# A change to a kernel

A Trainium2 kernel in raw Bass. Each change is traced through the code before it is run; then its result is given, and at the end why.

## The inputs

The reference program's inputs, by name, type and shape:

~~~text
x: float32 [6250, 128]
src: int32 [100000]
dst: int32 [100000]
edge_attr_128: float32 [100000, 128]
edge_type_8: int32 [100000]
L0_gnn_W: float32 [128, 128]
L0_gnn_b: float32 [128]
L0_gnn_We: float32 [128, 128]
L0_gnn_be: float32 [128]
L1_gnn_q_w: float32 [128, 128]
L1_gnn_q_b: float32 [128]
L1_gnn_k_w: float32 [128, 128]
L1_gnn_v_w: float32 [128, 128]
L1_gnn_out_w: float32 [128, 128]
L1_gnn_out_b: float32 [128]
L1_gnn_g1: float32 [128]
L1_gnn_b1: float32 [128]
L1_gnn_lin1_w: float32 [512, 128]
L1_gnn_lin1_b: float32 [512]
L1_gnn_lin2_w: float32 [128, 512]
L1_gnn_lin2_b: float32 [128]
L1_gnn_g2: float32 [128]
L1_gnn_b2: float32 [128]
L2_gnn_W1: float32 [8, 128, 256]
L2_gnn_root1: float32 [128, 256]
L2_gnn_b1: float32 [256]
L2_gnn_W2: float32 [8, 256, 128]
L2_gnn_root2: float32 [256, 128]
L2_gnn_b2: float32 [128]
L3_gnn_Wq: float32 [128, 128]
L3_gnn_bq: float32 [128]
L3_gnn_Wk: float32 [128, 128]
L3_gnn_bk: float32 [128]
L3_gnn_Wv: float32 [128, 128]
L3_gnn_bv: float32 [128]
L3_gnn_Wskip: float32 [128, 128]
L3_gnn_bskip: float32 [128]
L3_gnn_Wgate: float32 [256, 128]
L3_gnn_Wfuse: float32 [128, 128]
~~~

## The kernel

This version passes the check below. Parts that the changes do not touch are left out, as marked.

~~~python
from contextlib import ExitStack
import concourse.bass as bass
from concourse import mybir
P = 128
D = 128
N = 6250
E = 100000
NW = 50
NP = NW * P
REST = N - (N // P) * P
LASTW = N // P
T = 832
TB = 7
TA = TB * P
# ... lines 15 to 17 left out
S = 16
NS = T // S
HID = 256
FF = 512
MOST = (E + (NW - 1) * (P - 1)) // P
# ... lines 23 to 30 left out
class Chain:
    def __init__(self, eng, sem):
        self.eng, self.sem, self.n = eng, sem, 0
    def step(self, ins):
        ins.then_inc(self.sem, 1)
# ... lines 36 to 50 left out
def windows_of(nc, g, engine, first, count=4, at=TA, top=NW - 1):
    _, values = nc.values_load_multi_w_load_instructions(
        g.rows[0:1, bass.ds(first + at, count)], engines=(engine,), min_val=0, max_val=top,
        skip_runtime_bounds_check_because="tile_tables clamps every entry to this range")
    return values
# ... lines 56 to 64 left out
class Stage:
# ... lines 66 to 71 left out
    def sb(self, name, shape, dt=F32):
        return self.ctx.enter_context(self.nc.sbuf_tensor(f"{self.name}_{name}", shape, dt))
    def ps(self, name, shape=(P, 512), dt=F32):
        return self.ctx.enter_context(self.nc.psum_tensor(f"{self.name}_{name}", list(shape), dt))
def survey(nc, g, sem, a):
# ... lines 77 to 79 left out
    with Stage(nc, "sv") as st:
# ... lines 81 to 87 left out
        first = st.sb("first", [P, NW + 1])
# ... lines 89 to 100 left out
        pf, ps = st.ps("pf"), st.ps("ps")
# ... lines 102 to 107 left out
        with nc.Block() as block:
            @block.sync
            def _(sp):
# ... lines 111 to 118 left out
                sp.dma_start(g.x[0:REST, LASTW * D:(LASTW + 1) * D], a["x"][LASTW * P:N, :]).then_inc(x_in, 16)
# ... lines 120 to 127 left out
            def _(pool):
                nc.gpsimd.iota(g.iota_i[:, :], [[1, P]], base=0, channel_multiplier=0).then_inc(made, 1)
                nc.gpsimd.iota(g.tile_i[:, :], [[P, TB]], base=0, channel_multiplier=1).then_inc(made, 1)
# ... lines 131 to 257 left out
def tables(nc, g, sem, a, early, scratch):
# ... lines 259 to 261 left out
    K = NW // 5
# ... lines 263 to 269 left out
    with Stage(nc, "tb") as st:
# ... lines 271 to 280 left out
        ps = st.ps("ps")
# ... lines 282 to 294 left out
        with nc.Block() as block:
            @block.sync
            def _(sp):
# ... lines 298 to 304 left out
                sp.dma_start(g.rows[:, :], g.rows_d).then_inc(out, 16)
# ... lines 306 to 312 left out
                sp.dma_start(view(g.keys_d.tensor, P + T * P, [[P, 1], [1, P]]), pads[:, :]).then_inc(kept, 16)
# ... lines 314 to 337 left out
            def _(act):
# ... lines 339 to 350 left out
                for b in range(B8):
                    bank = pt[b % 2]
                    act.wait_ge(turned, b + 1)
                    if b == TB - 1:
                        nc.scalar.copy(g.late_src[:, :], bank[:, 0:P])
                        nc.scalar.copy(g.late[:, :, :].rearrange("p k e -> p (k e)"), bank[:, P:3 * P]).then_inc(taken, 1)
                    else:
                        bs = slice(min(b, TB - 1) * P, (min(b, TB - 1) + 1) * P)
                        nc.scalar.copy(g.src_i[:, bs], bank[:, 0:P])
                        nc.scalar.copy(g.dloc[:, bs], bank[:, P:2 * P])
# ... lines 361 to 371 left out
            def _(pe):
                for i in range(GR):
                    pe.wait_ge(built, 2 * (i + 1))
                    for k in range(W):
                        mm = nc.tensor.matmul(ps[:, 0:NW], low[:, i % 2, :, k], high[:, i % 2, :, k],
                                              start=(i == 0 and k == 0), stop=(i == GR - 1 and k == W - 1))
                    mm.then_inc(counted, 1)
# ... lines 379 to 388 left out
            def _(dve):
# ... lines 390 to 392 left out
                nc.vector.tensor_copy(lows[:, :, :], g.iota[0:EP, :].unsqueeze(2).broadcast_to([EP, P, W]))
                c.step(nc.vector.tensor_copy(highs[:, :, :], g.iota[0:EP, 0:NW].unsqueeze(2).broadcast_to([EP, NW, W])))
# ... lines 395 to 398 left out
                for i in range(GR):
# ... lines 400 to 409 left out
                    if i == LAY:
# ... lines 411 to 417 left out
                        c.step(nc.vector.scalar_tensor_tensor(ok[:, TB, :], g.iota[:, :], g.off[:, 0:1], ok[:, TB, :],
# ... lines 419 to 447 left out
def make_masks(nc, g, dve, c):
    key, least, edge, edgei, ends, mask = g.key, g.least, g.edge, g.edgei, g.ends, g.mask
    nc.vector.memset(least[:, :], 100.0 * FAR)
    nc.vector.memset(key[T - (TB - 1) * P:, TB - 1, :], -1.0)
# ... lines 452 to 466 left out
def store_masks(g, act):
# ... lines 468 to 471 left out
    for b in range(TB):
        n = min(P, T - b * P)
# ... lines 474 to 476 left out
def sort_edges(nc, g, sem, src, dst, etype, attr):
    LO, HI = P, NW
    S = 4
    with Stage(nc, "so") as st:
# ... lines 481 to 486 left out
        before = st.sb("before", [EP, EP])
        pay_s, idx_s = st.sb("pay_s", [EP, S, 4], I32), st.sb("idx_s", [EP, S], I32)
        frow = st.sb("frow", [EP, S, D])
        ps, pb = st.ps("ps"), st.ps("pb")
        pld, numbered, counted, mm, placed, staged, passed, out = (
# ... lines 492 to 495 left out
        with nc.Block() as block:
# ... lines 497 to 517 left out
            def _(dve):
                with dve.If(dve.value_load(g.unsorted[0:1, 0:1], min_val=0, max_val=E) > 0):
                    c = Chain(dve, placed)
                    nc.vector.memset(ones[:, :], 1.0)
                    c.step(nc.vector.tensor_scalar(before[:, :], g.iota[0:EP, 0:EP], g.tile_f[0:EP, 0:1], None, ALU.is_gt))
# ... lines 523 to 526 left out
                    for turn in range(2):
                        bins = (LO, HI)[turn]
                        if turn:
                            dve.wait_ge(pld, 64)
                        col = pay[:, :, 1]
                        if turn == 0:
# ... lines 533 to 537 left out
                        first = c.n
                        with dve.Fori(0, bins) as b:
                            c.n = first + b
                            c.step(nc.vector.tensor_scalar(mask[:, :], digit[:, :], g.iota[0:EP, bass.ds(b, 1)], None,
                                                           ALU.is_equal, ALU.add, accum_out=count[:, bass.ds(b, 1)]))
                        c.n = first + bins
                        nc.vector.engine_nop().then_inc(counted, 1)
                        dve.wait_ge(mm, turn + 1)
# ... lines 546 to 550 left out
                        first = c.n
                        with dve.Fori(0, bins) as b:
                            c.n = first + 4 * b
                            c.step(nc.vector.tensor_scalar(mask[:, :], digit[:, :], g.iota[0:EP, bass.ds(b, 1)], None,
# ... lines 555 to 559 left out
                        c.n = first + 4 * bins
# ... lines 561 to 566 left out
            def _(pe):
                with pe.If(pe.value_load(g.unsorted[0:1, 0:1], min_val=0, max_val=E) > 0):
                    for turn in range(2):
                        pe.wait_ge(counted, turn + 1)
                        nc.tensor.matmul(ps[0:EP, 0:P], before[:, :], count[:, :], start=True, stop=True)
                        nc.tensor.matmul(pb[0:EP, 0:P], g.ones[0:EP, 0:EP], count[:, :],
                                         start=True, stop=True).then_inc(mm, 1)
            @block.gpsimd
            def _(pool):
                with pool.If(pool.value_load(g.unsorted[0:1, 0:1], min_val=0, max_val=E) > 0):
                    nc.gpsimd.iota(pay[:, :, 3:4], [[1, EC], [0, 1]], base=0, channel_multiplier=EC).then_inc(staged, 1)
                    def stage(i, s):
                        nc.gpsimd.tensor_copy(idx_s[:, s:s + 1], posi[:, bass.ds(i * S + s, 1)]).then_inc(staged, 1)
                    for turn in range(2):
                        pool.wait_ge(numbered, turn + 1)
                        with pool.Fori(0, EC // S) as i:
# ... lines 583 to 586 left out
                            pool.wait_ge(staged, 2 * turn * EC + 2 * S * (i + 1) + 1)
                            pool.nop(nofuse=True)
                            for s in range(S):
                                pool.indirect_dma_start(g.pass_d[turn],
                                                        bass.IndirectOffsetOnAxis(idx_s[:, s:s + 1], 0),
                                                        pay_s[:, s, :], None).then_inc(sent[turn][s], 16)
                            for s in range(S):
                                pool.wait_ge(sent[turn][s], 16 * (i + 1))
# ... lines 595 to 608 left out
class Nodes:
    EACH = 5
    def __init__(self, nc, g, sem, st, name, weights, biases, transposed, scale, queries):
# ... lines 612 to 623 left out
        self.loads = 3 + sum(b is not None for b in biases)
    def window(self, engine, k):
        return window_of(self.nc, self.g, engine, k)
    def x_of(self, v):
        return self.g.x[:, bass.ds(v * D, D)]
# ... lines 629 to 634 left out
    def load(self, sp):
        for k in range(3):
            sp.dma_start(self.w[:, k * D:(k + 1) * D], self.weights[k]).then_inc(self.ld, 16)
            if self.biases[k] is not None:
                sp.dma_start(self.bias[:, k * D:(k + 1) * D], self.biases[k].partition_broadcast(P)).then_inc(self.ld, 16)
    def prepare(self, dve):
# ... lines 641 to 643 left out
        for k in range(3):
            if self.biases[k] is None:
# ... lines 646 to 650 left out
    def keep(self, sp, k):
        first = k - self.EACH + 1
        sp.wait_ge(self.joined, k + 1)
        sp.dma_start(self.g.late_d[:, first * 2 * D:(k + 1) * 2 * D],
                     self.pairs[:, k // self.EACH % 2, :, :, :].rearrange("p w k f -> p (w k f)")).then_inc(self.kept, 16)
    def store(self, sp, k):
        v = self.window(mybir.EngineType.SP, k)
        sp.wait_ge(self.biased, k + 1)
        sp.dma_start(self.g.pair_d[bass.ds(v * P, P), :], self.vk[:, :]).then_inc(self.stored, 16)
# ... lines 660 to 662 left out
    def stats(self, act, k):
        nc = self.nc
        v = self.window(mybir.EngineType.Activation, k)
        act.nop(nofuse=True)
        nc.scalar.activation(self.junk[:, :], self.x_of(v), ACT.Identity,
# ... lines 668 to 672 left out
        nc.scalar.activation(self.junk[:, :], self.x_of(v), ACT.Square, bias=self.less[:, :],
# ... lines 674 to 677 left out
    def scales(self, dve, k):
        nc = self.nc
        dve.wait_ge(self.rooted, k + 1)
        nc.vector.reciprocal(self.rstd[:, :], self.rstd[:, :]).then_inc(self.scaled, 1)
        dve.wait_ge(self.scaled, 2 * k + 1)
        nc.vector.tensor_tensor(self.shift[:, :], self.less[:, :], self.rstd[:, :], ALU.mult).then_inc(self.scaled, 1)
    def join(self, dve, k):
        v = self.window(mybir.EngineType.DVE, k)
        dve.wait_ge(self.normed, k + 1)
        if k >= 2 * self.EACH:
            dve.wait_ge(self.kept, 16 * (k // self.EACH - 1))
        self.nc.vector.tensor_tensor(self.both_of(k), self.x_of(v), self.h_of(k), ALU.add).then_inc(self.joined, 1)
    def norm(self, act, k):
        v = self.window(mybir.EngineType.Activation, k)
        act.wait_ge(self.scaled, 2 * k + 2)
        if k >= 2 * self.EACH:
            act.wait_ge(self.kept, 16 * (k // self.EACH - 1))
        act.nop(nofuse=True)
        self.nc.scalar.activation(self.h_of(k), self.x_of(v), ACT.Relu, bias=self.shift[:, :],
                                  scale=self.rstd[:, :]).then_inc(self.normed, 1)
    def turn(self, pe, k):
        pe.wait_ge(self.normed, k + 1)
        if k >= 1:
            pe.wait_ge(self.moved, k)
        self.nc.tensor.transpose(self.pt[:, 0:D], self.h_of(k), self.g.ident[:, :]).then_inc(self.turned, 1)
    def move(self, act, k):
        act.wait_ge(self.turned, k + 1)
        if k >= 1:
            act.wait_ge(self.projected, k)
        self.nc.scalar.copy(self.ht[:, :], self.pt[:, 0:D]).then_inc(self.moved, 1)
    def project(self, pe, k, first=False):
        pe.wait_ge(self.moved, k + 1)
        if not first:
            pe.wait_ge(self.biased, k)
            pe.wait_ge(self.queried, k)
        self.nc.tensor.matmul(self.po[:, 0:3 * D], self.ht[:, :], self.w[:, :], start=True, stop=True) \
            .then_inc(self.projected, 1)
    def add_bias(self, dve, k, first=False):
        v = self.window(mybir.EngineType.DVE, k)
        dve.wait_ge(self.projected, k + 1)
        self.nc.vector.tensor_tensor(self.query_of(v), self.po[:, 2 * D:3 * D], self.bias[:, 2 * D:],
                                     ALU.add).then_inc(self.queried, 1)
        if not first:
            dve.wait_ge(self.stored, 16 * k)
# ... lines 722 to 756 stand in the diff
                act.wait_ge(nodes.ready, 1)
                for k in range(NW):
# ... lines 759 to 823 stand in the diff
    G = 4
    B = 4
    H = 8
    N1 = T // R
    W0 = 2 * D + RELS
    WARM = 6
    acc, table = g.acc0, g.node_d
    DVE_, ACT_, SP_ = mybir.EngineType.DVE, mybir.EngineType.Activation, mybir.EngineType.SP
    with Stage(nc, "l0e") as st:
        rows = st.sb("rows", [P, R, 2 * D])
        sel = st.sb("sel", [P, 2, G, P])
        narrow = st.sb("narrow", [P, 2, P, G], BF16)
        numbers, dloc16 = st.sb("numbers", [P, P, G], BF16), st.sb("dloc16", [P, T], BF16)
        of_rel = st.sb("of_rel", [P, 2, G, RELS])
        w0, b0 = st.sb("w0", [P, 2, D]), st.sb("b0", [P, 2, D])
        w1, bq = st.sb("w1", [P, 3 * D]), st.sb("bq", [P, D])
        deg, both, part, more, has = (st.sb("deg", [P, 1]), st.sb("both", [P, 2]), st.sb("part", [P, 2]), st.sb("more", [P, 1]),
                                      st.sb("has", [P, 1]))
        ndst, eps = st.sb("ndst", [P, 1]), st.sb("eps", [P, 1])
        zz = st.sb("z", [P, 4, D])
        z, zt, wraw = zz[:, 0:2, :], zz[:, 2:4, :], zz[:, :, :].rearrange("p k f -> p (k f)")
        total, less, var = st.sb("total", [P, 1]), st.sb("less", [P, 1]), st.sb("var", [P, 1])
        rstd, shift = st.sb("rstd", [P, 1]), st.sb("shift", [P, 1])
        junk, hc, ht = st.sb("junk", [P, D]), st.sb("hc", [P, D]), st.sb("ht", [P, D])
        vk, prod = st.sb("vk", [P, 2 * D]), st.sb("prod", [P, D])
        ps = [st.ps(f"ps{b}") for b in range(B)]
        pzt, pz, ph, pv = st.ps("pzt"), st.ps("pz"), st.ps("ph"), st.ps("pv")
        gathered = [sem(f"l0e_g{r}") for r in range(R)]
        loaded = [sem(f"l0e_a{r}") for r in range(R)]
        (chosen, widened, summed, added, ld, dv, turned_w, ready, degreed, degreed_step, rooted0, scaled0, mixed, biased0, turned0, moved0,
         multiplied0, x_done, squared, rooted, scaled, normed, turned, moved, projected, queried, halved, multiplied,
         scored, x_kept, ht_kept, stored) = (
            sem("l0e_" + k) for k in (
                "chosen", "widened", "summed", "added", "ld", "dv", "turnw", "ready", "degreed", "dstep", "root0", "scaled0", "mixed", "biased0",
                "turned0", "moved0", "mult0", "x_done", "squared", "rooted", "scaled", "normed", "turned", "moved",
                "projected", "queried", "vk", "multiplied", "scored", "x_kept", "ht_kept", "stored"))
        def here(k):
            return 0 <= k < NW
        def reach(eng, one, value):
            if value > 0:
                eng.wait_ge(one, value)
        def cols(v, n=D):
            return bass.ds(v * n, n)
        with nc.Block() as block:
            @block.gpsimd
            def _(pool):
                for t in range(T):
                    if t >= R and t % G == 0:
                        pool.wait_ge(summed, t - R + G)
                    pool.indirect_dma_start(rows[:, t % R, 0:D], None, table,
                                            bass.IndirectOffsetOnAxis(g.src_i[:, t:t + 1], 0)).then_inc(gathered[t % R], 16)
            @block.sync
            def _(sp):
# ... lines 877 to 886 left out
                def store(k):
                    if here(k):
                        v = window_of(nc, g, SP_, k)
                        sp.wait_ge(halved, k + 1)
                        sp.dma_start(g.pair_d[bass.ds(v * P, P), :], vk[:, :]).then_inc(stored, 16)
                def steps(features):
                    def rows_of(i):
                        first = windows_of(nc, g, SP_, R * i, R, 0, E - P)
                        for r in range(R):
                            e0 = first[r]
                            reach(sp, summed, R * (i - 1) + r + 1)
                            sp.dma_start(rows[:, r, D:2 * D], features[bass.ds(e0, P), :]).then_inc(loaded[r], 16)
                            if r == 8:
                                keep_turned(i - 6)
                                store(i - 6)
# ... lines 902 to 917 left out
                for i in range(N1, N1 + 4):
                    keep_turned(i - 6)
                    store(i - 6)
# ... lines 921 to 925 left out
            def _(act):
                def widen(n, b):
                    act.wait_ge(chosen, n + 1)
                    reach(act, summed, G * (n - 1))
                    nc.scalar.copy(sel[:, b, :, :], narrow[:, b, :, :].rearrange("p n t -> p t n")).then_inc(widened, 1)
# ... lines 931 to 968 left out
                def move(k):
                    act.wait_ge(turned, k + 1)
                    reach(act, projected, k)
                    reach(act, ht_kept, 16 * k)
                    nc.scalar.copy(ht[:, :], ph[:, 0:D]).then_inc(moved, 1)
                def steps(i, tiles=True, more=True):
# ... lines 975 to 984 left out
                    if here(i - 5):
                        move(i - 5)
# ... lines 987 to 1005 left out
            def _(pe):
                def tile(i, r):
                    if r % G == 0:
                        pe.wait_ge(widened, 4 * i + r // G + 1)
                    reach(pe, added, R * i + r - B + 1)
                    pe.wait_ge(gathered[r], 16 * (i + 1))
                    pe.wait_ge(loaded[r], 16 * (i + 1))
                    nc.tensor.matmul(ps[r % B][:, 0:2 * D], sel[:, r // G % 2, r % G, :], rows[:, r, :], start=True, stop=True)
                    nc.tensor.matmul(ps[r % B][:, 2 * D:W0], sel[:, r // G % 2, r % G, :], of_rel[:, r // G % 2, r % G, :],
                                     start=True, stop=True).then_inc(summed, 1)
# ... lines 1016 to 1026 left out
                def turn(k):
                    pe.wait_ge(normed, k + 1)
                    reach(pe, moved, k)
                    nc.tensor.transpose(ph[:, 0:D], hc[:, :], g.ident[:, :]).then_inc(turned, 1)
                def project(k):
                    pe.wait_ge(moved, k + 1)
                    reach(pe, queried, k)
                    reach(pe, halved, k)
                    nc.tensor.matmul(pv[:, 0:3 * D], ht[:, :], w1[:, :], start=True, stop=True).then_inc(projected, 1)
                def steps(i, tiles=True):
                    for r in range(R):
# ... lines 1038 to 1041 left out
                        if r == 8:
                            if here(i - 4):
                                multiply_sums(i - 4)
                            if here(i - 5):
                                turn(i - 5)
                        if r == 12 and here(i - 5):
                            project(i - 5)
                steps(0)
                pe.wait_ge(ld, 128)
                for k in range(3):
                    mm = nc.tensor.transpose(pv[:, k * D:(k + 1) * D], wraw[:, k * D:(k + 1) * D], g.ident[:, :])
                mm.then_inc(turned_w, 1)
# ... lines 1054 to 1063 left out
            def _(dve):
                c = Chain(dve, dv)
                def add(t, s, w):
                    dve.wait_ge(summed, t + 1)
                    reach(dve, added, t)
                    one = acc[:, bass.ds(w * W0, W0)]
                    nc.vector.tensor_tensor(one, one, ps[s][:, 0:W0], ALU.add).then_inc(added, 1)
                def choose(n, b):
# ... lines 1072 to 1075 left out
                    reach(dve, summed, G * (n - 1))
                    nc.vector.tensor_tensor(
                        of_rel[:, b, :, :], g.rel[:, bass.ds(G * n, G)].unsqueeze(2).broadcast_to([P, G, RELS]),
                        g.iota[:, 0:RELS].unsqueeze(1).broadcast_to([P, G, RELS]), ALU.is_equal).then_inc(chosen, 1)
                held = {}
                def look_ahead(t0):
                    held["ws"] = windows_of(nc, g, DVE_, t0)
# ... lines 1083 to 1113 left out
                def scales(k):
                    dve.wait_ge(rooted, k + 1)
                    nc.vector.reciprocal(rstd[:, :], rstd[:, :]).then_inc(scaled, 1)
                    dve.wait_ge(scaled, 2 * k + 1)
                    nc.vector.tensor_tensor(shift[:, :], less[:, :], rstd[:, :], ALU.mult).then_inc(scaled, 1)
# ... lines 1119 to 1130 left out
                def ranked(i):
                    if i >= 5 and i - 3 < NW:
                        return windows_of(nc, g, DVE_, i - 5, 4, 2 * TA)[0:3]
                    return [window_of(nc, g, DVE_, i - k) if here(i - k) else None for k in (5, 4, 3)]
                def steps(i, tiles=True, more=True):
                    v5, v4, v3 = held["ranks"]
                    for q in range(R // G):
                        if tiles:
                            group(R * i + (q - 1) * G)
                        if tiles and (more or q < 3):
                            choose(4 * i + q + 1, (q + 1) % 2)
                        if tiles:
                            look_ahead(R * i + q * G)
                        if q == 1:
                            held["ranks"] = ranked(i + 1)
                        if q == 0 and here(i - 5):
                            scales(i - 5)
# ... lines 1148 to 1155 left out
                nc.vector.tensor_copy(numbers[:, :, :], g.iota[:, :].unsqueeze(2).broadcast_to([P, P, G]))
                c.step(nc.vector.tensor_copy(dloc16[:, :], g.dloc[:, 0:T]))
# ... lines 1158 to 1182 left out
                group(T - G)
                for i in range(N1, N1 + 3):
                    steps(i, tiles=False)
def after_first(nc, g, sem):
    W0 = 2 * D + RELS
    acc3 = g.acc0[:, :].rearrange("p (w f) -> p w f", f=W0)
    with Stage(nc, "l0b") as st:
        pc = st.ps("pc")
        dv, restored, lined = (sem("l0b_" + k) for k in ("dv", "restored", "lined"))
        with nc.Block() as block:
            @block.tensor
            def _(pe):
                pe.wait_ge(restored, 1)
                nc.tensor.matmul(pc[:, 0:NS], g.ones[0:1, :], g.dloc[0:1, 0:T:S], start=True, stop=True).then_inc(lined, 1)
            @block.vector
            def _(dve):
                c = Chain(dve, dv)
                late = slice((TB - 1) * P, TB * P)
                nc.vector.tensor_copy(g.dloc[:, late], g.late[:, 0, :]).then_inc(restored, 1)
                nc.vector.tensor_reduce(g.deg[:, :], acc3[:, :, 2 * D:], X, ALU.add)
                nc.vector.tensor_copy(g.src_i[:, late], g.late_src[:, :])
                c.step(nc.vector.tensor_copy(g.rel[:, late], g.late[:, 1, :]))
# ... lines 1205 to 1209 left out
class Outputs:
    H = 2
    AW = D + H
    EACH = NW + 2
    FEW = 3
    LOADS = -(-NW // FEW) + 1
    def __init__(self, nc, g, sem, st, a, out, acc):
# ... lines 1217 to 1228 left out
        self.landed = [sem(f"l3o_landed{b}") for b in range(2)]
# ... lines 1230 to 1247 left out
    def wait_landed(self, eng, k):
        j = self.place(k)[0]
        eng.wait_ge(self.landed[j % 2], 16 * (j // 2 + 1 + (j == self.LOADS - 1)))
    def fetch(self, sp, j):
        if j >= 2:
            sp.wait_ge(self.done, self.FEW * (j - 1))
        if j < self.LOADS - 1:
            first, n = j * self.FEW, min(self.FEW, NW - j * self.FEW)
            sp.dma_start(self.pairs[j % 2][:, 0:n, :, :].rearrange("p w k f -> p (w k f)"),
                         self.g.late_d[:, first * 2 * D:(first + n) * 2 * D]).then_inc(self.landed[j % 2], 16)
            return
        for i in range(2):
            at = self.window_rank(sp, i)
            sp.dma_start(self.pairs[j % 2][:, i, :, :].rearrange("p k f -> p (k f)"),
                         self.g.late_d[:, bass.ds(at * 2 * D, 2 * D)]).then_inc(self.landed[j % 2], 16)
# ... lines 1263 to 1267 left out
    def store(self, sp, k):
        if k == 0:
            sp.wait_ge(self.clamped, 1)
        if k < NW:
            v = windows_of(self.nc, self.g, mybir.EngineType.SP, k + P // 2, count=1, at=2 * TA, top=LASTW - 1)[0]
            sp.wait_ge(self.done, k + 1)
            sp.dma_start(self.out[bass.ds(v * P, P), :], self.res[:, k % 2, :]).then_inc(self.sent[k % 2], 16)
            return
        if k == NW:
            for one in self.sent:
                sp.wait_ge(one, 16 * (NW // 2))
        v = LASTW - 1 + k - NW
        rows = min(P, N - v * P)
        sp.wait_ge(self.done, k + 1)
        sp.dma_start(self.out[v * P:v * P + rows, :], self.res[0:rows, k % 2, :]).then_inc(self.sent[k % 2], 16)
# ... lines 1283 to 1285 left out
    def share(self, act, k):
# ... lines 1287 to 1291 left out
        for h in range(self.H):
            at = h * (D // self.H)
            act.nop(nofuse=True)
            ins = nc.scalar.activation(self.z[:, at:at + D // self.H], self.acc[:, self.part(v, at, D // self.H)],
                                       ACT.Copy, scale=self.den[:, h:h + 1])
        ins.then_inc(self.evened, 1)
    def part(self, v, at, n):
        return bass.ds(v * self.AW + at, n) if not isinstance(v, int) else slice(v * self.AW + at, v * self.AW + at + n)
    def move(self, act, k):
        act.wait_ge(self.turned, k + 1)
        if k >= 1:
            act.wait_ge(self.gated, k)
        self.nc.scalar.copy(self.ht[:, :], self.po[:, 0:D]).then_inc(self.moved, 1)
# ... lines 1305 to 1313 left out
    def turn(self, pe, k):
        self.wait_landed(pe, k)
        if k >= 1:
            pe.wait_ge(self.acted, k)
        self.nc.tensor.transpose(self.po[:, 0:D], self.h_of(k), self.g.ident[:, :]).then_inc(self.turned, 1)
# ... lines 1319 to 1362 left out
def attention_edges(nc, g, sem, name, heads, queries, first, acc, aw, outputs=None):
    HD = D // heads
    G = 4
    GS = S // G
    R = 48
    RG = R // G
    V = 4
    own = 2 * heads if first else heads
    late = outputs is not None
# ... lines 1372 to 1374 left out
    with Stage(nc, name) as st:
        o = outputs(st) if late else None
        rows = g.xh[:, 0:R * 2 * D].rearrange("p (r f) -> p r f", f=2 * D)
# ... lines 1378 to 1380 left out
        sel = st.sb("sel", [P, V, G, P])
# ... lines 1382 to 1394 left out
        join = st.sb("join", [P, 2, P])
# ... lines 1396 to 1406 left out
        ps = [st.ps(f"ps{b}") for b in range(NB)]
        pw = [st.ps(f"pw{b}") for b in range(2)]
        px = [pw[b][:, 0:2 * P].rearrange("p (k s h) -> p k s h", k=2, h=HS) for b in range(2)]
        gathered = [sem(f"{name}_g{r}") for r in range(RG)]
# ... lines 1411 to 1421 left out
        with nc.Block() as block:
            @block.gpsimd
            def _(pool):
                for t in range(MOST):
                    n = t // G
                    if t >= R and t % G == 0:
                        pool.wait_ge(weighted, n - RG + 1)
                    pool.indirect_dma_start(rows[:, t % R, :], None, g.pair_d,
                                            bass.IndirectOffsetOnAxis(g.src_i[:, t:t + 1], 0)).then_inc(gathered[n % RG], 16)
# ... lines 1431 to 1459 left out
            def _(pe):
                held = {}
                def look_up(n):
# ... lines 1463 to 1468 left out
                    for i in range(G):
                        mm = nc.tensor.matmul(pq[n % 2][:, i * D:(i + 1) * D], wide[:, n // GS % 2, n % GS * G + i, :],
                                              queries[:, bass.ds(ws[i] * D, D)], start=True, stop=True)
                    mm.then_inc(looked, 1)
# ... lines 1473 to 1490 left out
                def turn_weights(b):
# ... lines 1492 to 1494 left out
                    mm = nc.tensor.transpose(px[b % 2][:, 0, :, :].rearrange("p s h -> p (s h)"), ex[:, :], g.ident[:, :])
                    if first:
                        pe.wait_ge(firsts, b + 1)
                        mm = nc.tensor.transpose(px[b % 2][:, 1, :, :].rearrange("p s h -> p (s h)"), mf[:, :], g.ident[:, :])
                    mm.then_inc(ex_turned, 1)
# ... lines 1500 to 1507 left out
                def sum_up(t):
                    n = t // G
                    if t % G == 0:
                        pe.wait_ge(weighted, n + 1)
                        pe.wait_ge(beside, n + 1)
                        pe.wait_ge(sel_made, n + 1)
                    if t >= TB3 * NB and t % TB3 == 0:
                        pe.wait_ge(added, t - TB3 * (NB - 1))
                    nc.tensor.matmul(slot(t), sel[:, n % V, t % G, :], ve[:, n % V, t % G, :],
                                     start=True, stop=True).then_inc(summed, 1)
# ... lines 1518 to 1569 left out
            def _(act):
# ... lines 1571 to 1595 left out
                def widen_choice(n):
                    act.wait_ge(chosen, n + 1)
                    if n >= V:
                        act.wait_ge(summed, G * (n - V + 1))
                    nc.scalar.copy(sel[:, n % V, :, :], narrow[:, n % 2, :, :].rearrange("p n t -> p t n")).then_inc(sel_made, 1)
                def put_beside(n):
                    b = n // GS
                    act.wait_ge(taken, b + 1)
                    if n >= V:
                        act.wait_ge(summed, G * (n - V + 1))
                    k = n % GS * G
                    if first:
                        ins = nc.scalar.copy(ve[:, n % V, :, D:].rearrange("p i (k h) -> p i k h", k=2),
                                             weights[:, b % 2, :, k:k + G, :].rearrange("p k i h -> p i k h"))
                    else:
                        ins = nc.scalar.copy(ve[:, n % V, :, D:], weights[:, b % 2, 0, k:k + G, 0:heads])
                    ins.then_inc(beside, 1)
# ... lines 1613 to 1646 left out
            def _(dve):
                windows = {}
# ... lines 1649 to 1654 left out
                def choose(n):
                    if n >= 2:
                        dve.wait_ge(sel_made, n - 1)
# ... lines 1658 to 1660 left out
                def product(n):
                    r = n % RG * G
                    dve.wait_ge(gathered[n % RG], 16 * (G * (n // RG) + min(G, MOST - n * G)))
# ... lines 1664 to 1666 left out
                    nc.vector.tensor_tensor(prod[:, n % 2, :, :], pq[n % 2][:, :].rearrange("p (s f) -> p s f", f=D),
                                            rows[:, r:r + G, D:], ALU.mult).then_inc(used, 1)
# ... lines 1669 to 1720 left out
                def take_top(b):
# ... lines 1722 to 1727 left out
                    nc.vector.tensor_tensor(top[:, :], join[:, 0, :], join[:, 1, :], ALU.max).then_inc(topped, 1)
# ... lines 1729 to 1748 left out
                def scale_lead(b):
# ... lines 1750 to 1752 left out
                    if b >= 1:
                        dve.wait_ge(added, S * b)
# ... lines 1755 to 1759 left out
                def weigh(n):
                    k, r = n % GS * G, n % RG * G
                    dve.wait_ge(taken, n // GS + 1)
                    if n >= V:
                        dve.wait_ge(summed, G * (n - V + 1))
# ... lines 1765 to 1768 left out
                def add(t):
                    if t not in windows:
                        ws = windows_of(nc, g, mybir.EngineType.DVE, t)
                        windows.update({t + i: ws[i] for i in range(G)})
                    w = windows.pop(t)
                    dve.wait_ge(summed, min(T, t // TB3 * TB3 + TB3))
                    if t % S == 0:
                        dve.wait_ge(scaled, 2 * (t // S) + 2)
                    if t >= 1:
                        dve.wait_ge(added, t)
                    part = acc[:, bass.ds(w * aw, aw)]
                    nc.vector.tensor_tensor(part, part, slot(t), ALU.add).then_inc(added, 1)
# ... lines 1781 to 1785 left out
                nc.vector.tensor_copy(numbers[:, :, :], g.iota[:, :].unsqueeze(2).broadcast_to([P, P, G])).then_inc(ready, 1)
                nc.vector.tensor_copy(dloc16[:, :], g.dloc[:, 0:T]).then_inc(ready, 1)
# ... lines 1788 to 1885 left out
                if late:
                    dve.wait_ge(added, T)
# ... lines 1888 to 1894 left out
def layer1(nc, g, sem, a, queries, own):
    H = 8
    AW = D + 2 * H
    K = FF // P
    G = 4
    NG = -(-NW // G)
    PARTS = [0, 4, 16, 28, 40, NW]
    CH = 400
    NCH = NP // CH
    RZ = 6
    with Stage(nc, "l1") as st:
        with Stage(nc, "l1acc") as sacc:
# ... lines 1907 to 1911 left out
            with Stage(nc, "l1d") as sd:
# ... lines 1913 to 1948 left out
                with nc.Block() as block:
# ... lines 1950 to 2005 left out
                    def _(pe):
                        pe.wait_ge(ob_in, 32)
                        nc.tensor.transpose(pw[0][:, 0:D], oraw[:, :], g.ident[:, :]).then_inc(wt, 1)
                        def turn(k):
                            lo, hi = of_group(k)
                            pe.wait_ge(summed, k + 1)
                            if k >= 2:
                                pe.wait_ge(moved, k - 1)
                            for j in range(hi - lo):
                                mm = nc.tensor.transpose(pt[k % 2][:, j * D:(j + 1) * D], acc3[:, lo + j, 0:D], g.ident[:, :])
                            mm.then_inc(turned, 1)
# ... lines 2017 to 2029 left out
                        for k in range(K):
                            mm = nc.tensor.transpose(pw[1][:, k * P:(k + 1) * P], w1r[:, k, :], g.ident[:, :])
                        mm.then_inc(wt, 1)
                        for k in range(K):
                            mm = nc.tensor.transpose(pw[2][:, k * P:(k + 1) * P], w2r[:, k * P:(k + 1) * P], g.ident[:, :])
                        mm.then_inc(wt, 1)
# ... lines 2036 to 2043 left out
                        def narrow(i):
                            if i >= 2:
                                pe.wait_ge(added, i - 1)
                            for k in range(K):
                                pe.wait_ge(leaked, i * K + k + 1)
                                mm = nc.tensor.matmul(pf[i % 2][:, 0:CH], w2[:, k, :], ff[:, (i * K + k) % (2 * K), :],
                                                      start=(k == 0), stop=(k == K - 1))
                            mm.then_inc(fused, 1)
# ... lines 2052 to 2060 left out
                    def _(dve):
# ... lines 2062 to 2081 left out
                        def add_own(k):
# ... lines 2083 to 2085 left out
                            nc.vector.tensor_tensor(acc3[:, lo:hi, 0:D], acc3[:, lo:hi, 0:D], v3[:, lo:hi, :],
                                                    ALU.add).then_inc(summed, 1)
# ... lines 2088 to 2092 left out
                        def count(part, k, lo, hi, sem_, need):
                            dve.wait_ge(sem_, need)
                            ins = nc.vector.bn_stats(part[:, k, :], yt[:, lo:min(hi, N)])
                            ins.then_inc(dv, 1)
# ... lines 2097 to 2122 left out
                        def widen_in(i):
                            if i >= 3:
                                dve.wait_ge(added, i - 2)
# ... lines 2126 to 2133 left out
                        def add_in(i):
                            dve.wait_ge(fused, i + 1)
                            dve.wait_ge(x1_ready, i + 1)
                            nc.vector.scalar_tensor_tensor(yt[:, i * CH:(i + 1) * CH], pf[i % 2][:, 0:CH], vec[:, 2:3],
                                                           x1[:, i % 3, :], ALU.add, ALU.add).then_inc(added, 1)
# ... lines 2139 to 2152 left out
def messages(nc, g, sem, spare, w, rest, yt, yc, norm, ps):
    W = 4
    K = -(-NW // W)
# ... lines 2156 to 2167 left out
    with nc.Block() as block:
# ... lines 2169 to 2177 left out
        def _(act):
# ... lines 2179 to 2198 left out
            def move(v):
                act.wait_ge(turned, v + 1)
                if v >= 2:
                    act.wait_ge(mult, 4 * (v - 1))
                nc.scalar.copy(ht[:, v % 2, :], pt[v % 2][:, 0:D]).then_inc(moved, 1)
# ... lines 2204 to 2232 left out
        def _(pe):
            def turn_back(k):
# ... lines 2235 to 2238 left out
                for j in range(hi - lo):
                    mm = nc.tensor.transpose(pz[k % 2][:, j * D:(j + 1) * D], yc[:, k % 2, j * D:(j + 1) * D], g.ident[:, :])
                mm.then_inc(back, 1)
            def turn(v):
                pe.wait_ge(normed, v + 1)
                if v >= 2:
                    pe.wait_ge(moved, v - 1)
                nc.tensor.transpose(pt[v % 2][:, 0:D], g.h[:, v * D:(v + 1) * D], g.ident[:, :]).then_inc(turned, 1)
# ... lines 2247 to 2262 left out
        def _(dve):
# ... lines 2264 to 2278 left out
            def scales(k):
                lo, hi = of_group(k)
                dve.wait_ge(rooted, k + 1)
                c.step(nc.vector.reciprocal(rstd[:, lo:hi], rstd[:, lo:hi]))
                nc.vector.tensor_tensor(shift[:, lo:hi], less[:, lo:hi], rstd[:, lo:hi], ALU.mult).then_inc(scaled, 1)
# ... lines 2284 to 2305 left out
def gather_relations(nc, g, sem, name, table, index, width, acc, a):
    R = 16
    G = 4
    B = 5
    LAG = 3
    K3 = 3 * RELS
    with Stage(nc, name) as st:
        rows = st.sb("rows", [P, R, width])
        sel = st.sb("sel", [P, 2, G, P])
# ... lines 2315 to 2319 left out
        ps = [st.ps(f"ps{b}") for b in range(B)]
# ... lines 2321 to 2329 left out
        gathered = [sem(f"{name}_g{r}") for r in range(R)]
        local_in = [sem(f"{name}_local{b}") for b in range(2)]
        dv, split, selt_made, counted, marked, weighed, coef_made, sel_made, summed, added = (
            sem(f"{name}_{k}") for k in ("dv", "split", "selt", "counted", "marked", "weighed", "coef", "sel", "summed",
# ... lines 2334 to 2338 left out
        with nc.Block() as block:
            @block.gpsimd
            def _(pool):
                for t in range(MOST):
                    if t >= R and t % G == 0:
                        pool.wait_ge(summed, t - R + G)
                    pool.indirect_dma_start(rows[:, t % R, :], None, table,
                                            bass.IndirectOffsetOnAxis(index[:, t:t + 1], 0)).then_inc(gathered[t % R], 16)
            @block.sync
            def _(sp):
                def store(k):
                    v = window_of(nc, g, mybir.EngineType.SP, k)
                    sp.wait_ge(taken, 2 * k + 2)
                    sp.dma_start(g.msg2_d[bass.ds(v * P, P), :], msg[:, k % 2, :]).then_inc(stored[k % 2], 16)
# ... lines 2353 to 2374 left out
            def _(act):
# ... lines 2376 to 2380 left out
                for k in range(NW):
                    v = window_of(nc, g, mybir.EngineType.Activation, k)
                    nc.scalar.copy(xc[:, :], g.h[:, bass.ds(v * D, D)]).then_inc(own_out, 1)
                    act.wait_ge(added, tiles_before(k))
# ... lines 2385 to 2403 left out
            def _(pe):
                def count(s, k0, k1):
# ... lines 2406 to 2408 left out
                    for k in range(k0, k1):
                        if k % G == 0:
                            ws = windows_of(nc, g, mybir.EngineType.PE, s * S + k)
                        mm = nc.tensor.matmul(pn[:, k * K3:(k + 1) * K3], selt[:, s % 2, k, :],
                                              counts[:, bass.ds(ws[k % G] * K3, K3)], start=True, stop=True)
                    if k1 == S:
                        mm.then_inc(counted, 1)
# ... lines 2416 to 2421 left out
                def turn(k):
                    pe.wait_ge(picked, k + 1)
                    pe.wait_ge(own_moved, k + 1)
                    for j in range(2):
                        nc.tensor.matmul(pt[:, j * P:(j + 1) * P], hc[:, j * P:(j + 1) * P], g.ident[:, :],
                                         start=True, stop=False)
                        mm = nc.tensor.matmul(pt[:, j * P:(j + 1) * P], w_own[:, j * P:(j + 1) * P], xt[:, :],
                                              start=False, stop=True)
                    mm.then_inc(turned, 1)
                def multiply_root(k):
                    pe.wait_ge(moved, 2 * k + 2)
                    for j in range(2):
                        mm = nc.tensor.matmul(pr, ht[:, k % 2, j * P:(j + 1) * P], root[:, j, :],
                                              start=(j == 0), stop=(j == 1))
                    mm.then_inc(rooted, 1)
                def multiply(k, b):
                    pe.wait_ge(taken, 2 * k + b)
                    for j in range(2):
                        mm = nc.tensor.matmul(pm[:, :], ht[:, k % 2, j * P:(j + 1) * P],
                                              w[:, j, 4 * b:4 * b + 4, :].rearrange("p r o -> p (r o)"),
                                              start=(j == 0), stop=(j == 1))
                    mm.then_inc(mult, 1)
                pe.wait_ge(split, 1)
                count(0, 0, S)
                for t in range(T):
                    s, k = t // S, t % S
                    if t % G == 0:
                        pe.wait_ge(sel_made, t // G + 1)
                    if t >= B:
                        pe.wait_ge(added, t - B + 1)
                    if t < MOST:
                        pe.wait_ge(gathered[t % R], 16 * (t // R + 1))
                    nc.tensor.matmul(ps[t % B][:, 0:width], sel[:, t // G % 2, t % G, :], rows[:, t % R, :],
                                     start=True, stop=True).then_inc(summed, 1)
# ... lines 2456 to 2476 left out
            def _(dve):
# ... lines 2478 to 2501 left out
                def add(t, w):
                    dve.wait_ge(summed, t + 1)
                    if t >= 1:
                        dve.wait_ge(added, t)
                    part = acc[:, bass.ds(w * width, width)]
                    nc.vector.tensor_tensor(part, part, ps[t % B][:, 0:width], ALU.add).then_inc(added, 1)
# ... lines 2508 to 2527 left out
                for n in range(T // G):
# ... lines 2529 to 2533 left out
                    if n >= 2:
                        dve.wait_ge(summed, (n - 1) * G)
                    if q == 0:
                        dve.wait_ge(coef_made, s + 1)
                    for j in range(G):
                        t = n * G + j
                        ins = nc.vector.tensor_scalar(sel[:, n % 2, j, :], g.iota[:, :], g.dloc[:, t:t + 1],
                                                      g.coef[:, t:t + 1], ALU.is_equal, ALU.mult)
                        if j == G - 1:
                            ins.then_inc(sel_made, 1)
# ... lines 2544 to 2566 left out
def layer3(nc, g, sem, a, out):
    H = 2
# ... lines 2569 to 2581 left out
def gnn_stack(nc, a, out):
    with ExitStack() as ctx:
        sem = Semaphores(nc)
        def sb(name, shape, dt=F32):
            return ctx.enter_context(nc.sbuf_tensor(name, shape, dt))
        g = Held()
        g.iota_i, g.tile_i = sb("iota_i", [P, P], I32), sb("tile_i", [P, TB], I32)
        g.iota, g.tile_f = sb("iota", [P, P]), sb("tile_f", [P, TB])
# ... lines 2590 to 2593 left out
        g.dloc, g.rel, g.coef = sb("dloc", [P, TA]), sb("rel", [P, TA]), sb("coef", [P, TA])
# ... lines 2595 to 2598 left out
        g.rows = sb("rows", [1, 2 * TA + P], I32)
# ... lines 2600 to 2624 left out
        first = middle.enter_context(Stage(nc, "l1t"))
# ... lines 2626 to 2659 left out
~~~

## The check

Each version is built for the chip and then run in the instruction-level simulator with its race detector on. The run must end, and the outputs must be finite and agree with the reference within bounds. A version can fail by a data race, a semaphore race, a deadlock, NaN or inf, wrong values, a read of memory that it has not written, or a refusal by the build. The simulator fills memory that was never written with NaN and refuses most reads of bytes that still belong to an earlier tile.

## Change 1, to the kernel above

~~~diff
--- before.py
+++ after.py
@@ -722,35 +722,41 @@
         self.nc.vector.tensor_tensor(self.vk[:, :], self.po[:, 0:2 * D], self.bias[:, 0:2 * D],
                                      ALU.add).then_inc(self.biased, 1)
 def gather_nodes(nc, g, sem, name, table, index, coef, weights, biases, scale, queries):
-    R = 32
     G = 4
+    R = 48
+    RG = R // G
     B = 6
-    V = 4
+    AHEAD = B - 1
+    N = T // G
+    TURN, PROJECT, BIAS = 6, 7, 8
     with Stage(nc, name) as st:
         rows = st.sb("rows", [P, R, D])
-        sel = st.sb("sel", [P, V, G, P])
+        sel = st.sb("sel", [P, B, G, P])
         ps = [st.ps(f"ps{b}") for b in range(B)]
         nodes = Nodes(nc, g, sem, st, name, weights, biases, False, scale, queries)
-        gathered = [sem(f"{name}_g{r}") for r in range(R // G)]
+        gathered = [sem(f"{name}_g{r}") for r in range(RG)]
         sel_made, summed, added = sem(name + "_sel"), sem(name + "_summed"), sem(name + "_added")
+        def landed(n):
+            return 16 * (G * (n // RG) + min(G, MOST - n * G))
         with nc.Block() as block:
             @block.gpsimd
             def _(pool):
                 for t in range(MOST):
                     n = t // G
                     if t >= R and t % G == 0:
-                        pool.wait_ge(summed, t - R + G)
+                        pool.wait_ge(summed, n - RG + 1)
                     pool.indirect_dma_start(rows[:, t % R, :], None, table, bass.IndirectOffsetOnAxis(index[:, t:t + 1], 0)) \
-                        .then_inc(gathered[n % (R // G)], 16)
+                        .then_inc(gathered[n % RG], 16)
             @block.sync
             def _(sp):
                 nodes.load(sp)
                 for k in range(NW):
                     if k % nodes.EACH == nodes.EACH - 1:
                         nodes.keep(sp, k)
-                    if k >= 1:
-                        nodes.store(sp, k - 1)
-                nodes.store(sp, NW - 1)
+                    if k >= 4:
+                        nodes.store(sp, k - 4)
+                for k in range(NW - 4, NW):
+                    nodes.store(sp, k)
                 nodes.land(sp)
             @block.scalar
             def _(act):
@@ -759,65 +765,72 @@
                     act.wait_ge(added, min(S * (k + 3) + 12, T))
                     nodes.stats(act, k)
                     nodes.norm(act, k)
-                    nodes.move(act, k)
+                    if k >= 2:
+                        nodes.move(act, k - 2)
+                nodes.move(act, NW - 2)
+                nodes.move(act, NW - 1)
             @block.tensor
             def _(pe):
                 pe.wait_ge(nodes.ready, 1)
-                for t in range(T):
-                    n, i, r = t // G, t // S, t % S
-                    if t % G == 0:
-                        pe.wait_ge(sel_made, n + 1)
-                        if t < MOST:
-                            pe.wait_ge(gathered[n % (R // G)], 16 * (G * (n // (R // G)) + min(G, MOST - t)))
-                    if t % 2 == 0 and t >= B:
-                        pe.wait_ge(added, t - B + 2)
-                    nc.tensor.matmul(ps[t % B][:, 0:D], sel[:, n % V, t % G, :], rows[:, t % R, :],
-                                     start=True, stop=True).then_inc(summed, 1)
-                    if i >= 4 and r == 8:
-                        nodes.turn(pe, i - 4)
-                    if i >= 4 and r == 12:
-                        nodes.project(pe, i - 4, first=i == 4)
-                for k in range(NS - 4, NW):
-                    nodes.turn(pe, k)
+                for n in range(N):
+                    i, q = n // (S // G), n % (S // G)
+                    pe.wait_ge(sel_made, n + 1)
+                    if n >= B:
+                        pe.wait_ge(added, G * (n - B + 1))
+                    if n * G < MOST:
+                        pe.wait_ge(gathered[n % RG], landed(n))
+                    for j in range(G):
+                        mm = nc.tensor.matmul(ps[n % B][:, j * D:(j + 1) * D], sel[:, n % B, j, :], rows[:, n % RG * G + j, :],
+                                              start=True, stop=True)
+                    mm.then_inc(summed, 1)
+                    if i >= TURN and q == 0:
+                        nodes.turn(pe, i - TURN)
+                    if i >= PROJECT and q == 2:
+                        nodes.project(pe, i - PROJECT, first=i == PROJECT)
+                for k in range(NS - PROJECT, NW):
+                    if k >= NS - TURN:
+                        nodes.turn(pe, k)
                     nodes.project(pe, k)
             @block.vector
             def _(dve):
                 windows = []
                 def make_sel(n):
-                    if n >= V:
-                        dve.wait_ge(summed, G * (n - V + 1))
-                    for s in range(G):
-                        t = n * G + s
-                        ins = nc.vector.tensor_scalar(sel[:, n % V, s, :], g.iota[:, :], g.dloc[:, t:t + 1],
+                    if n >= B:
+                        dve.wait_ge(summed, n - B + 1)
+                    for j in range(G):
+                        t = n * G + j
+                        ins = nc.vector.tensor_scalar(sel[:, n % B, j, :], g.iota[:, :], g.dloc[:, t:t + 1],
                                                       coef[:, t:t + 1], ALU.is_equal, ALU.mult)
                     ins.then_inc(sel_made, 1)
-                def add(t):
-                    if t % S == 0:
-                        windows[:] = windows_of(nc, g, mybir.EngineType.DVE, t, S)
-                    x = nodes.x_of(windows[t % S])
-                    if t % 2 == 0:
-                        dve.wait_ge(summed, t + 2)
-                    if t >= 1:
-                        dve.wait_ge(added, t)
-                    nc.vector.tensor_tensor(x, x, ps[t % B][:, 0:D], ALU.add).then_inc(added, 1)
+                def add(n):
+                    if n % (S // G) == 0:
+                        windows[:] = windows_of(nc, g, mybir.EngineType.DVE, n * G, S)
+                    dve.wait_ge(summed, n + 1)
+                    for j in range(G):
+                        t = n * G + j
+                        x = nodes.x_of(windows[t % S])
+                        if t >= 1:
+                            dve.wait_ge(added, t)
+                        nc.vector.tensor_tensor(x, x, ps[n % B][:, j * D:(j + 1) * D], ALU.add).then_inc(added, 1)
                 nodes.prepare(dve)
-                make_sel(0)
-                make_sel(1)
-                for n in range(T // G):
+                for n in range(AHEAD):
+                    make_sel(n)
+                for n in range(N):
                     i, q = n // (S // G), n % (S // G)
-                    if n + 2 < T // G:
-                        make_sel(n + 2)
-                    for s in range(G):
-                        add(n * G + s)
+                    if n + AHEAD < N:
+                        make_sel(n + AHEAD)
+                    add(n)
+                    if q == 0 and i >= BIAS:
+                        nodes.add_bias(dve, i - BIAS, first=i == BIAS)
                     if q == 1 and i >= 4:
                         nodes.scales(dve, i - 4)
                     if q == 2 and i >= 4:
                         nodes.join(dve, i - 4)
-                    if q == 3 and i >= 4:
-                        nodes.add_bias(dve, i - 4, first=i == 4)
-                for k in range(NS - 4, NW):
-                    nodes.scales(dve, k)
-                    nodes.join(dve, k)
+                for k in range(NS - BIAS, NW):
+                    late = {NS - BIAS: NW - 2, NS - BIAS + 2: NW - 1}.get(k)
+                    if late is not None:
+                        nodes.scales(dve, late)
+                        nodes.join(dve, late)
                     nodes.add_bias(dve, k)
 def gather_first(nc, g, sem, a, queries, own):
     R = 16
~~~

### Trace

1. Diff by hunk.
 - Constants: `R` 32→48, `RG`=12, `B`=6 kept, `AHEAD`=5, a local `N`=208, `TURN, PROJECT, BIAS`=6,7,8. `rows` grows from 16 to 24 KiB per partition, `sel` from 8 to 12 KiB. There are 12 `gathered` semaphores.
 - Pool: its wait on `summed` counts groups.
 - SP: `store` trails by 4.
 - ACT: `move` trails by 2.
 - PE: four matmuls fill one bank, with one `summed` per group; turn and project move later.
 - DVE: `make_sel` and `add` go by group, and `add_bias` moves to i-8 with a new tail.

2. Names and shapes. The local `N` is seen only in this function and its closures. `MOST` = 106223//128 = 829 and `T//G` = 208. `ps` is [P,512] fp32, and `j*D:(j+1)*D` ends at 512, exactly one 2 KiB bank. Six `ps` plus `pt` and `po` make 8 banks, as before. SBUF grows by 12 KiB; many held tensors are left out, so no total can be formed.

3. Does `start=True` four times in one bank lose data? By the Trainium skill's PSUM page, `first_mm` clears bits over the bank but not data. Each slice gets one overwriting matmul and no later accumulation, so the earlier slices survive.

4. Gather ring. At t=48, n=12, Pool waits `summed` >= 1, so group 0 has released rows 0..3. At n=100 it waits 89, so group 88 is done, and 88%12 = 100%12 = 4. At n=207 it waits 196, so group 195 is done. `landed(0)`=64, `landed(12)`=128, and `landed(207)`=16*(68+1)=1104, matching 17 full groups and one gather on `gathered[3]`. Can a later gather fill an earlier count? Group n+12 on that semaphore is issued only after group n's matmuls, which needed the full count, so the answer is no.

5. Last group: t=829..831 have no gather. Rows 13..15 hold group 195's landed data, for which PE already waited. They are written and finite; the padding entries of `dloc`/`coef` are prepared in left-out lines, and their use is not changed.

6. Banks. PE at n=6 waits `added` >= 4, all of group 0. At n=100 it waits 380, groups 0..94, where 94%6 = 100%6. At n=207 it waits 808, groups 0..201. DVE's `add(n)` waits `summed` n+1, and the increment sits on the fourth matmul; the TensorE page has matmuls completing in program order. No reader and writer share a bank.

7. `sel` slots. Before the loop, groups 0..4 are made. At loop n=1, `make_sel(6)` waits `summed` >= 1, so slot 0 is read out. At n=202, `make_sel(207)` waits 202, already met by `add(201)`. PE n needs `sel_made` n+1, supplied by DVE step n-5, and `added` 4(n-5), supplied by step n-6. That cannot cycle.

8. `added` remains per tile: 832 increments, each add waiting for `added` >= t. ACT's `min(S * (k + 3) + 12, T)` thus keeps its meaning: 60 for k=0, 828 for k=48, 832 for k=49. The converted waits on `summed` are Pool's, `make_sel`'s and `add`'s; none still counts `summed` in tiles.

9. The removed immediate `move(k)` also made ACT wait `turned` k+1, hence norm k's completion, before stats k+1. What did that protect?
 - `shift`/`rstd` on DVE: `scales(k+1)` follows `join(k)`, which waits `normed` k+1. The tail keeps this order for 48 and 49.
 - `less`: norm k had waited `scaled` 2k+2, so DVE's read of it is over.
 - `rstd` rewritten by stats k+1 against norm k's read stays on ACT, which the skill describes as strict FIFO; FIFO alone is an issue statement. The tail lines of `stats` are left out, but the printed Square and the square root it feeds come later in the same queue, so the new rstd write depends on work behind the norm. This remains the least directly closed point.

10. Delayed readers of the `pairs` ring (10 slots). Norm k overwrites `h_of(k-10)` while `turn` is now later. ACT did `move(k-3)` before norm k, which waited `turned` k-2; so transpose k-10 is finished. `keep` is covered by `kept` >= 16*(k//5-1). `join` writes the other half of each pair under the same wait. `pt`, `ht`, `po`, `vk` keep their `moved`, `projected`, `biased`/`queried` and `stored` waits.

11. Steady deadlock trial, i=20. DVE q=0: `add_bias(12)` needs `projected` 13, from PE at i=19 q=2, and `stored` 192, from `store(11)` in SP iteration 15. SP's earlier `keep(14)` needs `joined` 15, done at i=18 q=2. When the keep falls in the same iteration, as for `add_bias(11)` at i=19, it is the same `keep(14)`, still before.
 PE q=0: `turn(14)` needs `moved` 14, so `move(13)`, behind norm 15, whose scales ran at i=19 q=1. PE q=2: `project(13)` needs `biased` 13, from DVE i=20 q=0. DVE q=1: `scales(16)` needs stats 16, behind `move(13)`, which needs turn 13 (i=19) and project 12 (i=19). Every edge points back.

12. First trips. `turn(0)` at i=6, `project(0)` at i=7 with first, `add_bias(0)` at i=8 with first. ACT's `move(0)` follows norm 2, whose scales run at i=6 q=1. PE's `turn(1)` at i=7 q=0 can then find `moved` 1.

13. Tail. The loops end at i=51 with turn 45, project 44, bias 43, join 47. DVE k=44: `scales(48)` needs stats 48 behind `move(45)`, which needs turn 45 and project 44, both in the loop. `join(48)`, then bias 44 with `store(43)`.
 PE starts at k=45: `project(45)` needs `moved` 46 and `biased` 45, satisfied. DVE bias 45 needs `store(44)`, SP iteration 48. At k=46, stats 49 is behind `move(46)`, needing turn 46 and project 45. `join(49)` then runs, `keep(49)` becomes ready, and SP proceeds to `store(45)`, which bias 46 needs. `move(47..49)` alternate with turn and project 47..49. SP finishes with stores 46..49, 50 in all.

14. `kept` is shared by consecutive keeps, on which SP has no mutual wait; the skill warns that two DMAs in flight can fill one count. `keep(9)` needs `joined` 10, and now also follows stores 0..4, hence biases 0..4 at i=12. That spaces it from `keep(4)` by queue waits at least as much as before; this change adds no such overlap.

15. Forecast: no printed line leads to a fault. The riskiest new access is the norm into the `pairs` ring with turn delayed, closed by `act.wait_ge(self.turned, k + 1)` in the preceding move. Remaining doubt is the 12 KiB of SBUF and the ACT reuse of `rstd`. A pass is expected.

Verdict before the run: it passes the check (chance of passing: 84 in 100).

### Result

The version passed the check. It also gave the right result on a Trainium2 chip.

## Why change 1 passed

A near version deadlocked:

~~~text
DeadlockException: Deadlock detected!
simulate(): machine quiescent with 5 timeline(s) still parked — deadlock:
  Core 0: ACT waits for DVE, DVE waits for PE, PE waits for ACT.
  The program has branches, so an instruction said to be still to come may never run.
  Core 0: ACT is stuck at I-111302 (EventSemaphore, just before kernel.py:696): l2f_scaled (Sem104) is 96 and must be >= 98. DVE I-124156 (Reciprocal, kernel.py:681) would add 1, but comes 7 instructions after I-166089, where DVE is stuck; 3 more instructions would add to it.
[cut]
~~~

From that version to this one:

~~~diff
--- before.py
+++ after.py
@@ -828,7 +828,8 @@
                         nodes.join(dve, i - 4)
                 for k in range(NS - BIAS, NW):
-                    if k >= NS - 4:
-                        nodes.scales(dve, k)
-                        nodes.join(dve, k)
+                    late = {NS - BIAS: NW - 2, NS - BIAS + 2: NW - 1}.get(k)
+                    if late is not None:
+                        nodes.scales(dve, late)
+                        nodes.join(dve, late)
                     nodes.add_bias(dve, k)
 def gather_first(nc, g, sem, a, queries, own):
~~~

The tail was the place most likely to break. ACT now runs `nodes.move(act, k - 2)` after `nodes.norm(act, k)`, so `move(46)` is queued behind `norm(48)`. That norm waits for `scaled` >= 2*48+2 = 98.

The near version ran `scales(48)` only at k=48 (`if k >= NS - 4`, with NS=52), after `add_bias(46)`. This bias needs `projected` 47, `project(46)` needs `moved` 47, and `move(46)` sits behind `norm(48)`. The cycle is closed. The message fits: ACT waits on `l2f_scaled`, which "is 96 and must be >= 98", DVE waits for PE and PE for ACT. That the DVE wait is the one in `add_bias(46)` is likely; the message does not name it.

Here `late = {NS - BIAS: NW - 2, NS - BIAS + 2: NW - 1}.get(k)` puts `scales(48)` at k=44 and `scales(49)` at k=46, each before that trip's bias. `scales(48)` needs stats 48, behind `move(45)`, which needs turn 45 and project 44, both in the main loop. `scales(49)` needs `move(46)`, hence turn 46 and project 45; project 45 needs `move(45)` and, of the biases, none later than bias 44. The rule comes from the code's waits and each queue's order.

The trace in hindsight. The forecast was right. Step 13 decided it: it walks the tail and finds each late `scales` reachable, though it does not say that running it later would deadlock. Step 14 is false in "now also follows stores 0..4": `keep(9)` followed stores 0..7 before. In both versions five stores lie between the two keeps, and `joined` 10 comes at i=13. The pass settles the build's space doubt from step 2. The chip gave the right result, but that run does not prove the ordering left open in step 9. Steps 2, 5 and 9 rested partly on left-out lines: the `pt`/`po` banks, the padding entries and the end of `stats`.

To carry over. When a stage of a software pipeline across engines is delayed, walk the drain after the main loop with real semaphore values. Check that each late producer is issued before the first wait on its own queue that depends on it through the other engines.
